# Transformer block: self-attention, cross-attention and gated feed-forward

A Trainium2 kernel in raw Bass, and a series of changes to it. Each change is traced through the code, then its result is given.

A preparation block loads the weights, splits them into high and low parts and builds identities; the attention block then runs all engines as separate streams over 32 batch items, two buffers for most names. Three plans, `FIRST`, `BODY` (looped 15 times) and `LAST`, list the jobs on the work, score and exponential PSUM banks. In each step of `BODY` one item is in cross-attention (`x`), one in self-attention (`s`) and one is being prepared (`c`). PE writes the banks, VectorE and ScalarE empty them, and GpSimd forms further bf16 parts. Semaphores order the streams: `at` turns a job's count into a threshold from a start value, a period per loop trip and, for the shared semaphores, the count of `FIRST`.

## The inputs

The reference program's inputs, by name, type and shape:

~~~text
x: float32 [32, 100, 320]
ctx_768: float32 [32, 361, 192]
L0_xattn_n1_g: float32 [320]
L0_xattn_n1_b: float32 [320]
L0_xattn_q1: float32 [320, 320]
L0_xattn_k1: float32 [320, 320]
L0_xattn_v1: float32 [320, 320]
L0_xattn_o1_w: float32 [320, 320]
L0_xattn_o1_b: float32 [320]
L0_xattn_n2_g: float32 [320]
L0_xattn_n2_b: float32 [320]
L0_xattn_q2: float32 [320, 320]
L0_xattn_k2: float32 [192, 320]
L0_xattn_v2: float32 [192, 320]
L0_xattn_o2_w: float32 [320, 320]
L0_xattn_o2_b: float32 [320]
L0_xattn_n3_g: float32 [320]
L0_xattn_n3_b: float32 [320]
L0_xattn_ff_w1: float32 [320, 2560]
L0_xattn_ff_b1: float32 [2560]
L0_xattn_ff_w2: float32 [1280, 320]
L0_xattn_ff_b2: float32 [320]
~~~

## The kernel

This version passes the check below. Parts that the changes do not touch are left out, as marked.

~~~python
from contextlib import ExitStack
import concourse.bass as bass
from concourse import mybir
F32 = mybir.dt.float32
F32R = mybir.dt.float32r
BF16 = mybir.dt.bfloat16
ALU = mybir.AluOpType
ACT = mybir.ActivationFunctionType
AX_X = mybir.AxisListType.X
B, N, D = 32, 100, 320
H, DH = 20, 16
J, C = 361, 192
FF = 1280
EPS = 1e-5
SCALE = DH ** -0.5
P = 128
U = 2
NT = B // U
SL = 6
KS = SL * DH
KM = KS + 3
JT = [(0, 120), (120, 120), (240, 121)]
JP = 362
G, HG = 4, 5
DVE_STEPS = {"first": 8, "body": 16, "last": 8}
POOL_STEPS = {"first": 21, "body": 44, "last": 23}
HB = 10
D1 = DH + 1
QH = 4
HC = H // QH
XB = [(0, 3), (3, HC)]
STEPS = {"first": [(None, None, 0), (None, 0, 1)], "body": [(0, 1, 0), (1, 0, 1)],
         "last": [(0, 1, None), (1, None, None)]}
NW = 3
EARLY = 8
NPT = 6
OF_CROSS, OF_NEXT = ("m2t", "o2x", "o2t", "o2"), ("h1", "q1", "k1", "v1", "q1t", "k1t")
def work_jobs(x, s, c):
    order = [("m1t", 0), ("m1t", 1), ("kc", 0), ("vc", 0), ("h1", 0), ("q1", 0), ("kc", 1), ("vc", 1),
             ("o1x", 0), ("o1x", 1), ("k1", 0), ("o1t", 0), ("v1", 0), ("m2t", 0), ("m2t", 1), ("o1", 0),
             ("kc", 2), ("vc", 2), ("h2", 0), ("q2", 0), ("kct", 0), ("kct", 1), ("kct", 2), ("kct", 3),
             ("q2t", 0), ("q2t", 1), ("kct", 4), ("kct", 5), ("q1t", 0), ("q1t", 1), ("o2x", 0), ("o2x", 1),
             ("k1t", 0), ("k1t", 1), ("kct", 6), ("kct", 7), ("o2t", 0), ("kct", 8), ("kct", 9), ("o2", 0)]
    whose = {kind: x if kind in OF_CROSS else c if kind in OF_NEXT else s for kind, _ in order}
    return [(kind, whose[kind], i) for kind, i in order if whose[kind] is not None]
def score_jobs(x, s, c):
    cross = [] if x is None else [(2, x, hd) for hd in range(H)]
    own = [] if s is None else [(1, s, g) for g in range(G)]
    coming = [] if s is None else [(2, s, hd) for hd in range(EARLY)]
    return own[:2] + cross[EARLY:9] + own[2:] + cross[9:] + coming
def exp_jobs(x, s, c):
    return ([] if s is None else [(1, s, g, 0) for g in range(G)]) + \
        ([] if x is None else [(2, x, g, j) for g in range(G) for j in range(3)])
def pv_jobs(x, s, c):
    return ([] if s is None else [(1, s, g) for g in range(G)]) + ([] if x is None else [(2, x, g) for g in range(G)])
class Plan:
# ... lines 57 to 64 left out
    def on_work(self, k):
        return sum(1 for b, _ in self.work_at.values() if b == k)
    def ahead(self, kind, u):
        return int(self.name == "body" and (kind in OF_NEXT or kind not in OF_CROSS and u == 0))
    def pv_before(self, job):
        i = self.exp_at[job] - NPT
        return self.pv.index(self.exp[i][:3]) + 1 if i >= 0 else 0
FIRST, BODY, LAST = Plan("first"), Plan("body"), Plan("last")
# ... lines 73 to 75 left out
def moments(plan, t):
    return [(When(plan, t), x, When(plan, t, plan.ahead("kc", s)), s, When(plan, t, plan.ahead("h1", c)), c)
            for x, s, c in STEPS[plan.name]]
# ... lines 79 to 82 left out
def build(nc, x, ctxT, n1_g, n1_b, q1, k1, v1, o1_w, o1_b, n2_g, n2_b, q2, k2, v2, o2_w, o2_b,
          n3_g, n3_b, ff_w1, ff_b1, ff_w2, ff_b2, out):
    x2_dram = nc.dram_tensor("x2_dram", [B * N, D], F32).ap()
# ... lines 86 to 88 left out
def attention_phase(nc, x, ctxT, n1_g, n1_b, qkv1, o1_w, o1_b, n2_g, n2_b, q2, k2, v2, o2_w, o2_b, x2_dram):
    with ExitStack() as ctx:
        def sb(name, shape, dt=F32):
            return ctx.enter_context(nc.sbuf_tensor(name, shape, dt))
# ... lines 93 to 95 left out
        wlo = {k: sb(f"w_{k}_lo", [P, kt, D], F32R) for k, (_, kt) in names.items()}
        vectors = {"n1_g": n1_g, "n1_b": n1_b, "n2_g": n2_g, "n2_b": n2_b, "o1_b": o1_b, "o2_b": o2_b}
        vec = {k: sb(f"{k}_rows", [N, D]) for k in vectors}
        identf = sb("identf", [P, P])
        identb = sb("identb", [P, P], BF16)
        neg_half, eps, one = sb("neg_half", [P, 1]), sb("eps", [P, 1]), sb("one", [P, 1])
        with ExitStack() as prep:
            raw = {k: prep.enter_context(nc.sbuf_tensor(f"w_{k}_raw", [P, kt, D], F32))
                   for k, (_, kt) in names.items()}
            weight_landed = {k: prep.enter_context(nc.semaphore(f"w_{k}_landed")) for k in names}
            vectors_landed = prep.enter_context(nc.semaphore("vectors_landed"))
            whi_made = prep.enter_context(nc.semaphore("whi_made"))
            ident_step = prep.enter_context(nc.semaphore("ident_step"))
            block = prep.enter_context(nc.Block())
            @block.sync
            def _(sp):
                for k, (w, kt) in names.items():
                    for p0, p1, tile, src in (rows3(w) if kt == 3 else rows2(w)):
                        sp.dma_start(raw[k][p0:p1, tile, :], src).then_inc(weight_landed[k], 16)
                for k, v in vectors.items():
                    src = v.rearrange("(a d) -> a d", a=1).broadcast_to([N, D])
                    sp.dma_start(vec[k][:], src).then_inc(vectors_landed, 16)
                sp.wait_ge(vectors_landed, 16 * len(vectors))
            @block.scalar
            def _(act):
                for k, (_, kt) in names.items():
                    act.wait_ge(weight_landed[k], 16 * (kt + 1))
                    nc.scalar.copy(whi[k][:], raw[k][:]).then_inc(whi_made, 1)
            @block.vector
            def _(dve):
                nc.vector.memset(neg_half[:], -0.5)
                nc.vector.memset(eps[:], EPS)
                nc.vector.memset(one[:], 1.0)
                for i, k in enumerate(names):
                    dve.wait_ge(whi_made, i + 1)
                    nc.vector.tensor_tensor(wlo[k][:], raw[k][:], whi[k][:].bitcast(F32), ALU.subtract)
            @block.gpsimd
            def _(pool):
                make_identity(nc, pool, identf, ident_step)
                pool.wait_ge(ident_step, 2)
                nc.gpsimd.tensor_copy(identb[:], identf[:])
        def two(name, shape, dt=F32):
            return [sb(f"{name}{u}", shape, dt) for u in range(U)]
        spacer = sb("spacer", [P, 1])
        xin = two("xin", [N, D])
        x1 = two("x1", [N, D])
        x2 = two("x2", [N, D])
        xres = two("xres", [N, D])
        h = two("h", [N, D + 64])
# ... lines 145 to 152 left out
        stack_k = two("stack_k", [N, H, SL, DH], BF16)
        rest_q = two("rest_q", [N, D])
        rest_k = two("rest_k", [N, D])
        stack_c = [sb(f"stack_c{i}", [n, H, SL, DH], BF16) for i, (_, n) in enumerate(JT)]
        rest_c = [sb(f"rest_c{i}", [n, D]) for i, (_, n) in enumerate(JT)]
        qT = two("qT", [KM, H, N], BF16)
        kT = two("kT", [KM, H, N], BF16)
        kcT = two("kcT", [KM, H, JP], BF16)
        vs = two("vs", [N, H, D1])
        vc = two("vc", [JT[2][1], 3, H, D1])
        ctx_raw = two("ctx_raw", [P, 2, J])
        ctx_hi = sb("ctx_hi", [P, 2, J], F32R)
        ctx_lo = sb("ctx_lo", [P, J], F32R)
        neg_max = two("neg_max", [N, H])
        max_rest = two("max_rest", [N, H])
        max_parts = two("max_parts", [N, H, 4], BF16)
# ... lines 169 to 171 left out
        work = [ctx.enter_context(nc.psum_tensor(f"work{i}", [P, 512], F32)) for i in range(NW)]
        score = [ctx.enter_context(nc.psum_tensor(f"score{i}", [P, 512], F32)) for i in range(2)]
        expin = [ctx.enter_context(nc.psum_tensor(f"expin{i}", [P, 512], F32)) for i in range(2)]
        attn = ctx.enter_context(nc.psum_tensor("attn", [P, 512], F32))
        PER, START, BEFORE = {}, {}, {}
        def sem(name, per, first=0):
            s = ctx.enter_context(nc.semaphore(name))
            PER[s], START[s] = per, first
            return s
        def shared(name, count):
            s = sem(name, count(BODY), 1)
            BEFORE[s] = count(FIRST)
            return s
        def start(eng, *sems):
            for s in sems:
                eng.sem_inc(s, START[s])
        def sem2(name, per, first=0):
            return [sem(f"{name}{u}", per, first) for u in range(U)]
        x_landed, ctx_landed, x2_stored = sem2("x_landed", 16), sem2("ctx_landed", 48), sem2("x2_stored", 16, 16)
        ones_set = sem("ones_set", 0)
        stats_made = sem2("stats_made", 2)
        h_made = sem2("h_made", 2)
        lo_made, o2_lo_made = sem2("lo_made", 3, 3), sem2("o2_lo_made", 1, 1)
        rest_q_made, rest_k_made, rest_c_made = sem2("rest_q_made", 2, 2), sem2("rest_k_made", 1, 1), sem2("rest_c_made", 3, 3)
        q2T_made = sem2("q2T_made", 2, 2)
        max_made = sem2("max_made", G + H, G + H)
        kcT_odd_made = sem2("kcT_odd_made", H // 4, H // 4)
        o_normed = sem2("o_normed", 4, 4)
        x1_made, x2_made = sem2("x1_made", 1, 1), sem2("x2_made", 1, 1)
        rstd_made = sem2("rstd_made", 2)
        xres_made = sem2("xres_made", 2)
        ctx_split = sem2("ctx_split", 1)
        stack_q_made, stack_k_made, stack_c_made = sem2("stack_q_made", 2), sem2("stack_k_made", 1), sem2("stack_c_made", 3)
        parts_made = sem2("parts_made", 4)
        hi_made, o2_hi_made = sem2("hi_made", 3), sem2("o2_hi_made", 1)
        p0_q_made, p0_k_made, p0_c_made = sem2("p0_q_made", 2), sem2("p0_k_made", 1), sem2("p0_c_made", 3)
        mT_made = sem2("mT_made", 4, 4)
        pv_copied = sem2("pv_copied", 2, 2)
        v_made, vc_made = sem2("v_made", 1, 1), sem2("vc_made", 3, 3)
        q1T_made, kT_made = sem2("q1T_made", 2, 2), sem2("kT_made", 2, 2)
        kcT_made = sem2("kcT_made", H // 4, H // 4)
        probs_made = shared("probs_made", lambda plan: len(plan.exp))
        work_ready = [shared(f"work_ready{k}", lambda plan: plan.on_work(k)) for k in range(NW)]
        score_ready = [shared(f"score_ready{k}", lambda plan: len(plan.score) // 2) for k in range(2)]
        exp_ready = [shared(f"exp_ready{k}", lambda plan: len(plan.exp) // 2) for k in range(2)]
        pv_made = shared("pv_made", lambda plan: len(plan.pv))
        dve_step = shared("dve_step", lambda plan: DVE_STEPS[plan.name])
        pool_step = shared("pool_step", lambda plan: POOL_STEPS[plan.name])
        def at(w, s, n):
            if s not in BEFORE:
                return w.t * PER[s] + (w.ahead * PER[s] + START[s] + n)
            if w.plan is FIRST:
                return START[s] + n
            return w.t * PER[s] + (START[s] + BEFORE[s] + n)
# ... lines 226 to 240 left out
        def wbank16(w, job):
            return wbank(w, job)[:, :].bitcast(BF16)
        def filled(w, job):
            k, n = w.plan.work_at[job]
            return work_ready[k], at(w, work_ready[k], n + 1)
# ... lines 246 to 256 left out
        def _(sp):
# ... lines 258 to 268 left out
            with sp.Fori(0, NT - 1) as t:
# ... lines 270 to 276 left out
                for u in range(U):
                    sp.wait_ge(x2_made[u], at(now, x2_made[u], 1))
                    sp.dma_start(x2_dram[t * U + u], x2[u][:]).then_inc(x2_stored[u], 16)
            now = When(LAST, NT - 1)
# ... lines 281 to 286 left out
        def _(pe):
# ... lines 288 to 303 left out
            def project(w, job, u, weight, n, halves=(0, 1)):
                dst, a, b = wbank(w, job)[0:N, 0:D], t_hi[u], t_lo[u]
                highs, lows = (hi_made[u], lo_made[u]) if n else (o2_hi_made[u], o2_lo_made[u])
                if 0 in halves:
                    fill(w, job)
                    pe.wait_ge(highs, at(w, highs, n or 1))
                    pe.matmul(dst, a[:, 0, :], whi[weight][:, 0, :], start=True, stop=False)
                    pe.matmul(dst, a[:, 0, :], wlo[weight][:, 0, :], start=False, stop=False)
                    pe.matmul(dst, a[:, 1, :], whi[weight][:, 1, :], start=False, stop=False)
                    pe.matmul(dst, a[:, 1, :], wlo[weight][:, 1, :], start=False, stop=False)
                if 1 in halves:
                    pe.wait_ge(lows, at(w, lows, n or 1))
                    pe.matmul(dst, b[:, 0, :], whi[weight][:, 0, :], start=False, stop=False)
                    pe.matmul(dst, b[:, 1, :], whi[weight][:, 1, :], start=False, stop=False)
                    pe.matmul(dst, a[:, 2, :], whi[weight][:, 2, :], start=False, stop=False)
                    done(w, pe.matmul(dst, a[:, 2, :], wlo[weight][:, 2, :], start=False, stop=True), job)
# ... lines 320 to 339 left out
            def transpose_context_stack(w, u, i):
                job = ("kct", u, i)
                fill(w, job)
                for k in range(2):
                    for jt, (j0, n) in enumerate(JT):
                        src = stack_c[jt][:, 2 * i + k].rearrange("p s d -> p (s d)")
                        mm = pe.transpose(wbank16(w, job)[0:KS, k * JP + j0:k * JP + j0 + n], src, identb[0:n, 0:n])
                done(w, mm, job)
# ... lines 348 to 371 left out
            def transpose_max(w, a, u):
                for i in range(2):
                    job = (f"m{a}t", u, i)
                    fill(w, job)
                    pe.wait_ge(parts_made[u], at(w, parts_made[u], (a - 1) * 2 + i + 1))
                    for k in range(HB):
                        mm = pe.transpose(wbank16(w, job)[KS:KM, k * N:(k + 1) * N], max_parts[u][:, i * HB + k, 0:3],
                                          identb[0:N, 0:N])
                    done(w, mm, job)
            def scores_for_exp(w, a, u, g, jt):
                e = w.plan.exp_at[a, u, g, jt]
                pe.wait_ge(probs_made, at(w, probs_made, max(e - 1, 0)))
                pe.wait_ge(mT_made[u], at(w, mT_made[u], (a - 1) * 2 + (g * HG + HG - 1) // HB + 1))
                j0, n = JT[jt] if a == 2 else (0, N)
                keys = kcT if a == 2 else kT
# ... lines 387 to 391 left out
            def times_v(w, a, u, g):
                if g == 0:
                    if a == 1:
                        pe.wait_ge(v_made[u], at(w, v_made[u], 1))
                    else:
                        pe.wait_ge(vc_made[u], at(w, vc_made[u], 3))
                tiles = range(3) if a == 2 else range(1)
                pe.wait_ge(probs_made, at(w, probs_made, w.plan.exp_at[a, u, g, tiles[-1]] + 1))
                for some in (range(QH), range(QH, HG)):
                    for jt in tiles:
# ... lines 402 to 410 left out
            def transpose_outputs(w, a, u):
                pe.wait_ge(pv_copied[u], at(w, pv_copied[u], a))
                for i, (c0, c1) in enumerate(XB):
                    job = (f"o{a}x", u, i)
# ... lines 415 to 419 left out
            def step(now, x, then, s, after, c):
                def cross(first, end):
                    for hd in range(first, end if x is not None else first):
                        cross_scores(now, x, hd)
                def early(first, end):
                    for hd in range(first, end if s is not None else first):
                        pe.wait_ge(q2T_made[s], at(then, q2T_made[s], 1))
                        cross_scores(then, s, hd)
                if x is not None:
                    pe.wait_ge(q2T_made[x], at(now, q2T_made[x], 2))
                def own_scores(first, end):
                    for g in range(first, end if s is not None else first):
                        pe.wait_ge(q1T_made[s], at(then, q1T_made[s], g // 2 + 1))
                        pe.wait_ge(kT_made[s], at(then, kT_made[s], g // 2 + 1))
                        self_scores(then, s, g)
                def context_stacks(first, end):
                    for i in range(first, end if s is not None else first):
                        pe.wait_ge(stack_c_made[s], at(then, stack_c_made[s], 3))
                        transpose_context_stack(then, s, i)
                own_scores(0, 2)
                cross(EARLY, 9)
                own_scores(2, 4)
                cross(9, 11)
                if s is not None:
                    transpose_max(then, 1, s)
                cross(11, 12)
                if s is not None:
                    project_context(then, s, 0, "kc")
                cross(12, 13)
# ... lines 449 to 458 left out
                if s is not None:
                    pe.wait_ge(pv_copied[s], at(then, pv_copied[s], 0))
                    times_v(then, 1, s, 0)
                    scores_for_exp(then, 1, s, 2, 0)
# ... lines 463 to 485 left out
                if s is not None:
                    pe.wait_ge(o_normed[s], at(then, o_normed[s], 2))
                    transpose_features(then, ("o1t", s, 0), s)
                if c is not None:
# ... lines 490 to 498 left out
                if x is not None:
                    scores_for_exp(now, 2, x, 0, 2)
                    scores_for_exp(now, 2, x, 1, 0)
                    if s is not None:
                        pe.wait_ge(pv_copied[s], at(then, pv_copied[s], 1))
                    else:
                        pe.wait_ge(pv_copied[1 - x], at(now, pv_copied[1 - x], 2))
                    times_v(now, 2, x, 0)
                    scores_for_exp(now, 2, x, 1, 1)
# ... lines 508 to 548 left out
                if x is not None:
                    pe.wait_ge(o_normed[x], at(now, o_normed[x], 4))
                    transpose_features(now, ("o2t", x, 0), x)
                context_stacks(8, 9)
                early(4, 6)
                context_stacks(9, 10)
                early(6, 7)
                if x is not None:
                    project(now, ("o2", x, 0), x, "o2", None)
                early(7, 8)
            start(pe, *work_ready, *score_ready, *exp_ready, pv_made)
            pe.wait_ge(ones_set, 3 * U + 1)
            for m in moments(FIRST, 0):
                step(*m)
            for job in FIRST.work[-NW:]:
                pe.wait_ge(*emptied(When(FIRST, 0), job))
            with pe.Fori(0, NT - 1) as t:
                for m in moments(BODY, t):
# ... lines 567 to 570 left out
        def _(dve):
            links = [0]
            def link(w, ins):
                links[0] += 1
                ins.then_inc(dve_step, 1)
                dve.wait_ge(dve_step, at(w, dve_step, links[0]))
            def centre(w, u, a, src):
                link(w, nc.vector.bn_stats(stats[u][:], src[:]))
# ... lines 579 to 590 left out
            def lows(w, job, u, n):
# ... lines 592 to 596 left out
                nc.vector.tensor_tensor(t_lo[u][:], v[:, 0:2, :], t_hi[u][:, 0:2, :].bitcast(F32),
                                        ALU.subtract).then_inc(made, 1)
            def rest(w, job, n, first, dst, made):
                nc.vector.tensor_tensor(heads(dst[:]), heads(wbank(w, job)[0:n, 0:D]), first,
                                        ALU.subtract).then_inc(made, 1)
            def rest_q_of(w, kind, u, n):
                dve.wait_ge(p0_q_made[u], at(w, p0_q_made[u], n))
                rest(w, (kind, u, 0), N, stack_q[u][:, :, 0, :], rest_q[u], rest_q_made[u])
            def rest_c_of(w, u, i):
                dve.wait_ge(p0_c_made[u], at(w, p0_c_made[u], i + 1))
                rest(w, ("kc", u, i), JT[i][1], stack_c[i][:, :, 0, :], rest_c[i], rest_c_made[u])
            def copy_q(w, kind, u):
                for i in range(2):
                    job = (kind, u, i)
                    dve.wait_ge(*filled(w, job))
                    nc.vector.tensor_copy(qT[u][0:KS, i * HB:(i + 1) * HB, :],
                                          wbank16(w, job)[0:KS, 0:HB * N].rearrange("p (h n) -> p h n", h=HB))\
                        .then_inc(q2T_made[u], 1)
            def maxima(w, a, u, i):
                k, n = w.plan.score_at[a, u, i]
                dve.wait_ge(score_ready[k], at(w, score_ready[k], n + 1))
                if a == 1:
                    dst, src = neg_max[u][:, i * HG:(i + 1) * HG], \
                        score[k][0:N, 0:HG * N].rearrange("p (h j) -> p h j", h=HG)
                else:
                    dst, src = neg_max[u][:, i:i + 1], score[k][0:N, 0:J]
                nc.vector.tensor_reduce(dst, src, AX_X, ALU.max, negate=True).then_inc(max_made[u], 1)
            def divide(w, a, u):
                for i, (c0, c1) in enumerate(XB):
# ... lines 626 to 634 left out
                    nc.vector.tensor_tensor(heads(h[u][:, h0 * DH:h1 * DH]), o[:, :, 0:DH], r,
                                            ALU.mult).then_inc(o_normed[u], 1)
            def add_residual(w, a, u, dst, made):
                job = (f"o{a}", u, 0)
                dve.wait_ge(*filled(w, job))
                dve.wait_ge(xres_made[u], at(w, xres_made[u], a))
                nc.vector.tensor_tensor(dst[:], wbank(w, job)[0:N, 0:D], xres[u][:], ALU.add).then_inc(made, 1)
            def copy_context(w, u, i):
                job = ("kct", u, i)
                dve.wait_ge(*filled(w, job))
                nc.vector.tensor_copy(kcT[u][0:KS, 2 * i:2 * i + 2, 0:J],
                                      wbank16(w, job)[0:KS, 0:2 * JP].rearrange("p (h j) -> p h j", h=2)[:, :, 0:J])\
                    .then_inc(kcT_odd_made[u], 1)
            def step(now, x, then, s, after, c):
                def early_maxima(first, end):
                    for hd in range(first, end if s is not None else first):
                        maxima(then, 2, s, hd)
                def own_maxima(first, end):
                    for g in range(first, end if s is not None else first):
                        maxima(then, 1, s, g)
                def cross_maxima(first, end):
                    for hd in range(first, end if x is not None else first):
                        maxima(now, 2, x, hd)
                own_maxima(0, 2)
                cross_maxima(EARLY, 9)
                own_maxima(2, 4)
                cross_maxima(9, 11)
                cross_maxima(11, 12)
                if c is not None:
                    dve.wait_ge(x_landed[c], at(after, x_landed[c], 16))
                    centre(after, c, 1, xin[c])
                cross_maxima(12, 13)
                if s is not None:
# ... lines 668 to 687 left out
                if s is not None:
                    add_residual(then, 1, s, x1[s], x1_made[s])
                    dve.wait_ge(x1_made[s], at(then, x1_made[s], 1))
                    centre(then, s, 2, x1[s])
                    rest_c_of(then, s, 2)
                    normalise(then, s, 2)
                    lows(then, ("h2", s, 0), s, 3)
                    rest_q_of(then, "q2", s, 2)
                    copy_context(then, s, 1)
                    copy_context(then, s, 3)
                    copy_q(then, "q2t", s)
                    copy_context(then, s, 5)
                if x is not None:
                    divide(now, 2, x)
                early_maxima(0, 4)
                if s is not None:
                    copy_context(then, s, 7)
                if x is not None:
                    lows(now, ("o2t", x, 0), x, None)
                early_maxima(4, 6)
                if s is not None:
                    copy_context(then, s, 9)
                early_maxima(6, 7)
                if x is not None:
                    dve.wait_ge(x2_stored[x], at(now, x2_stored[x], 0))
                    add_residual(now, 2, x, x2[x], x2_made[x])
                early_maxima(7, 8)
            start(dve, dve_step, *kcT_odd_made, *lo_made, *o2_lo_made, *rest_q_made, *rest_k_made, *rest_c_made, *q2T_made, *max_made,
                  *o_normed, *x1_made, *x2_made)
            nc.vector.memset(attn[:, :], 0.0).then_inc(ones_set, 1)
            for u in range(U):
                nc.vector.memset(kT[u][KS:KM, :, :], 1.0).then_inc(ones_set, 1)
                nc.vector.memset(kcT[u][KS:KM, :, :], 1.0).then_inc(ones_set, 1)
                nc.vector.memset(vs[u][:, :, DH:D1], 1.0)
                nc.vector.memset(vc[u][:, :, :, DH:D1], 1.0).then_inc(ones_set, 1)
            for m in moments(FIRST, 0):
                step(*m)
            assert links[0] == DVE_STEPS["first"], links
            links[0] = 0
            with dve.Fori(0, NT - 1) as t:
                for m in moments(BODY, t):
# ... lines 729 to 734 left out
        def _(act):
            def high(w, job, u, made):
                act.wait_ge(*filled(w, job))
                nc.scalar.copy(t_hi[u][:], wbank(w, job)[:, 0:3 * N].rearrange("p (k n) -> p k n", k=3))\
                    .then_inc(made, 1)
            def first_q(w, kind, u):
                job = (kind, u, 0)
                act.wait_ge(*filled(w, job))
                src = wbank(w, job)[0:N, 0:D]
                nc.scalar.copy(q_slots(stack_q[u], "last"), heads(src))
                nc.scalar.copy(q_slots(stack_q[u], 0), repeated(src, N, 2)).then_inc(p0_q_made[u], 1)
            def first_k(w, job, n, stack, made):
                act.wait_ge(*filled(w, job))
                nc.scalar.copy(k_slots(stack, 0), repeated(wbank(w, job)[0:n, 0:D], n, 3)).then_inc(made, 1)
            def copy_v(w, job, n, dst, made):
                act.wait_ge(*filled(w, job))
                nc.scalar.copy(dst[:, :, 0:DH], heads(wbank(w, job)[0:n, 0:D])).then_inc(made, 1)
            def context_parts(w, u, i):
                n = JT[i][1]
                first_k(w, ("kc", u, i), n, stack_c[i], p0_c_made[u])
                copy_v(w, ("vc", u, i), n, vc[u][0:n, i], vc_made[u])
            def exponentials(w, a, u, g, jt):
                e = w.plan.exp_at[a, u, g, jt]
                n = JT[jt][1] if a == 2 else N
                act.wait_ge(exp_ready[e % 2], at(w, exp_ready[e % 2], e // 2 + 1))
                act.wait_ge(pv_made, at(w, pv_made, w.plan.pv_before((a, u, g, jt))))
                nc.scalar.activation(probs[e % NPT][0:n, :], expin[e % 2][0:n, 0:HG * N], ACT.Exp,
                                     scale=SCALE).then_inc(probs_made, 1)
            def copy_product(w, a, u):
                act.wait_ge(pv_made, at(w, pv_made, w.plan.pv.index((a, u, G - 1)) + 1))
                nc.scalar.copy(pv[u][:], attn[:, 0:HC * N]).then_inc(pv_copied[u], 1)
            def copy_max(w, a, u):
                for i in range(2):
                    job = (f"m{a}t", u, i)
                    act.wait_ge(*filled(w, job))
                    nc.scalar.copy(qT[u][KS:KM, i * HB:(i + 1) * HB, :],
                                          wbank16(w, job)[KS:KM, 0:HB * N].rearrange("p (h n) -> p h n", h=HB))\
                        .then_inc(mT_made[u], 1)
            def copy_stack(w, kind, u, dst, made):
                for i in range(2):
                    job = (kind, u, i)
                    act.wait_ge(*filled(w, job))
                    nc.scalar.copy(dst[0:KS, i * HB:(i + 1) * HB, :],
                                   wbank16(w, job)[0:KS, 0:HB * N].rearrange("p (h n) -> p h n", h=HB))\
                        .then_inc(made, 1)
            def copy_context(w, u, i):
                job = ("kct", u, i)
                act.wait_ge(*filled(w, job))
                nc.scalar.copy(kcT[u][0:KS, 2 * i:2 * i + 2, 0:J],
                               wbank16(w, job)[0:KS, 0:2 * JP].rearrange("p (h j) -> p h j", h=2)[:, :, 0:J])\
                    .then_inc(kcT_made[u], 1)
            def step(now, x, then, s, after, c):
                def cross_exponentials(*tiles):
                    for g, jt in tiles if x is not None else ():
                        exponentials(now, 2, x, g, jt)
                if s is not None:
                    copy_max(then, 1, s)
                    context_parts(then, s, 0)
                    exponentials(then, 1, s, 0, 0)
                    exponentials(then, 1, s, 1, 0)
                if c is not None:
                    high(after, ("h1", c, 0), c, hi_made[c])
                if s is not None:
                    exponentials(then, 1, s, 2, 0)
                    exponentials(then, 1, s, 3, 0)
                if c is not None:
                    first_q(after, "q1", c)
                if s is not None:
                    copy_product(then, 1, s)
                    context_parts(then, s, 1)
                if c is not None:
                    first_k(after, ("k1", c, 0), N, stack_k[c], p0_k_made[c])
                if s is not None:
                    high(then, ("o1t", s, 0), s, hi_made[s])
                if c is not None:
                    copy_v(after, ("v1", c, 0), N, vs[c], v_made[c])
                if x is not None:
                    copy_max(now, 2, x)
                cross_exponentials((0, 0), (0, 1))
                if s is not None:
                    context_parts(then, s, 2)
                cross_exponentials((0, 2), (1, 0), (1, 1), (1, 2))
                if s is not None:
                    high(then, ("h2", s, 0), s, hi_made[s])
                cross_exponentials((2, 0), (2, 1))
                if s is not None:
                    first_q(then, "q2", s)
                cross_exponentials((2, 2))
                if s is not None:
                    copy_context(then, s, 0)
                cross_exponentials((3, 0))
                if s is not None:
                    copy_context(then, s, 2)
                cross_exponentials((3, 1), (3, 2))
                if s is not None:
                    copy_context(then, s, 4)
                if x is not None:
                    copy_product(now, 2, x)
                if c is not None:
                    copy_stack(after, "q1t", c, qT[c], q1T_made[c])
                    copy_stack(after, "k1t", c, kT[c], kT_made[c])
                if s is not None:
                    copy_context(then, s, 6)
                if x is not None:
                    high(now, ("o2t", x, 0), x, o2_hi_made[x])
                if s is not None:
                    copy_context(then, s, 8)
            start(act, probs_made, *pv_copied, *v_made, *vc_made, *q1T_made, *mT_made, *kT_made, *kcT_made)
            for m in moments(FIRST, 0):
                step(*m)
            with act.Fori(0, NT - 1) as t:
                for m in moments(BODY, t):
                    step(*m)
            for m in moments(LAST, NT - 1):
                step(*m)
        @block.gpsimd
        def _(pool):
            links = [0]
            def link(w, ins):
                links[0] += 1
                ins.then_inc(pool_step, 1)
                pool.wait_ge(pool_step, at(w, pool_step, links[0]))
            def inverse_deviation(w, u, a):
                pool.wait_ge(stats_made[u], at(w, stats_made[u], a))
                link(w, nc.gpsimd.tensor_tensor(var_eps[u][:], mv[u][:, 1:2], eps[0:N, :], ALU.add))
                nc.gpsimd.tensor_tensor(rstd[u][:], var_eps[u][:], neg_half[0:N, :], ALU.pow)\
                    .then_inc(rstd_made[u], 1)
            def residual(w, u, a, src):
                nc.gpsimd.tensor_tensor(xres[u][:], src[:], vec[f"o{a}_b"][:], ALU.add).then_inc(xres_made[u], 1)
            def split_context(w, after, u):
                pool.wait_ge(ctx_landed[u], at(after, ctx_landed[u], 48))
                link(w, nc.gpsimd.tensor_tensor(ctx_hi[:], ctx_raw[u][:], one[:].unsqueeze(2).broadcast_to([P, 2, J]),
                                                ALU.mult))
                link(w, nc.gpsimd.tensor_tensor(ctx_hi[64:P, 1, :], ctx_raw[u][64:P, 1, :],
                                                ctx_hi[64:P, 1, :].bitcast(F32), ALU.subtract))
                nc.gpsimd.tensor_tensor(ctx_lo[:], ctx_raw[u][:, 0, :], ctx_hi[:, 0, :].bitcast(F32),
                                        ALU.subtract).then_inc(ctx_split[u], 1)
            def more_parts(w, slots, stack, rest, n, made):
                link(w, nc.gpsimd.tensor_tensor(slots(stack, 1), repeated(rest[:], n, 2),
                                                one[0:n, :].unsqueeze(2).unsqueeze(3).broadcast_to([n, H, 2, DH]), ALU.mult))
                second = 1 if slots is q_slots else 3
                nc.gpsimd.tensor_tensor(slots(stack, 2), heads(rest[:]), stack[:, :, second, :], ALU.subtract)\
                    .then_inc(made, 1)
            def more_parts_q(w, u, n):
                pool.wait_ge(rest_q_made[u], at(w, rest_q_made[u], n))
                more_parts(w, q_slots, stack_q[u], rest_q[u], N, stack_q_made[u])
            def more_parts_c(w, u, i):
                pool.wait_ge(rest_c_made[u], at(w, rest_c_made[u], i + 1))
                more_parts(w, k_slots, stack_c[i], rest_c[i], JT[i][1], stack_c_made[u])
            def split_maxima(w, a, u, i):
                pool.wait_ge(max_made[u], at(w, max_made[u], (i + 1) * 2 if a == 1 else G + (i + 1) * HB))
                c = slice(i * HB, (i + 1) * HB)
                ones = one[0:N, :].broadcast_to([N, HB])
# ... lines 888 to 890 left out
                link(w, nc.gpsimd.tensor_tensor(parts[:, :, 1], r, ones, ALU.mult))
                nc.gpsimd.tensor_tensor(parts[:, :, 2], r, parts[:, :, 1], ALU.subtract).then_inc(parts_made[u], 1)
            def step(now, x, then, s, after, c):
                if s is not None:
                    for i in range(2):
                        split_maxima(then, 1, s, i)
                if c is not None:
                    inverse_deviation(after, c, 1)
                if s is not None:
                    more_parts_c(then, s, 0)
                if x is not None:
                    split_maxima(now, 2, x, 0)
                if c is not None:
                    more_parts_q(after, c, 1)
                if x is not None:
                    split_maxima(now, 2, x, 1)
                if s is not None:
                    pool.wait_ge(x2_made[s], at(then, x2_made[s], 0))
                    residual(then, s, 1, xin[s])
                    more_parts_c(then, s, 1)
                    inverse_deviation(then, s, 2)
                    residual(then, s, 2, x1[s])
                    more_parts_c(then, s, 2)
                    more_parts_q(then, s, 2)
                if c is not None:
                    pool.wait_ge(rest_k_made[c], at(after, rest_k_made[c], 1))
                    more_parts(after, k_slots, stack_k[c], rest_k[c], N, stack_k_made[c])
                    if s is not None:
                        pool.wait_ge(*filled(then, ("vc", s, 2)))
                    split_context(now, after, c)
# ... lines 921 to 932 left out
def make_identity(nc, pool, ident, step):
    nc.gpsimd.memset(ident[:], 0.0).then_inc(step, 1)
    pool.wait_ge(step, 1)
    nc.gpsimd.affine_select(out=ident[:], in_=ident[:], compare_op=ALU.not_equal, fill=1.0, base=0,
                            pattern=[[-1, P]], channel_multiplier=1).then_inc(step, 1)
TT = 5
NF = B * N // (P * TT)
FT = FF // P
W = TT * P // 2
FV_STEPS, FP_STEPS = 2 * TT, TT
def feed_forward_phase(nc, x2, n3_g, n3_b, ff_w1, ff_b1, ff_w2, ff_b2, out):
    with ExitStack() as ctx:
        def sb(name, shape, dt=F32):
            return ctx.enter_context(nc.sbuf_tensor(name, shape, dt))
# ... lines 947 to 953 left out
        CB = 640
        with ExitStack() as prep:
            NB1 = 2 * FF // CB
            raw = [prep.enter_context(nc.sbuf_tensor(f"w1_raw{i}", [P, 3, CB], F32)) for i in range(NB1)]
            w2_raw = [prep.enter_context(nc.sbuf_tensor(f"w2_raw{i}", [P, FT // 2, D], F32)) for i in range(2)]
            w1_landed = [prep.enter_context(nc.semaphore(f"w1_landed{i}")) for i in range(NB1)]
            w2_landed = [prep.enter_context(nc.semaphore(f"w2_landed{i}")) for i in range(2)]
            vectors_landed = prep.enter_context(nc.semaphore("vectors3_landed"))
            w_hi_made = prep.enter_context(nc.semaphore("w_hi_made"))
            ident_step = prep.enter_context(nc.semaphore("ident3_step"))
# ... lines 964 to 980 left out
            def _(act):
                for i in range(NB1):
                    act.wait_ge(w1_landed[i], 64)
                    nc.scalar.copy(w1_hi[:, :, i * CB:(i + 1) * CB], raw[i][:]).then_inc(w_hi_made, 1)
                for i in range(2):
                    act.wait_ge(w2_landed[i], 16)
                    c = slice(i * (FT // 2), (i + 1) * (FT // 2))
                    nc.scalar.copy(w2_hi[:, c, :], w2_raw[i][:]).then_inc(w_hi_made, 1)
            @block.vector
            def _(dve):
                nc.vector.memset(neg_half[:], -0.5)
                nc.vector.memset(eps[:], EPS)
                for i in range(NB1):
                    dve.wait_ge(w_hi_made, i + 1)
                    c = slice(i * CB, (i + 1) * CB)
                    nc.vector.tensor_tensor(w1_lo[:, :, c], raw[i][:], w1_hi[:, :, c].bitcast(F32),
                                            ALU.subtract)
                for i in range(2):
                    dve.wait_ge(w_hi_made, NB1 + i + 1)
                    c = slice(i * (FT // 2), (i + 1) * (FT // 2))
                    nc.vector.tensor_tensor(w2_lo[:, c, :], w2_raw[i][:], w2_hi[:, c, :].bitcast(F32), ALU.subtract)
            @block.gpsimd
            def _(pool):
                make_identity(nc, pool, identf, ident_step)
# ... lines 1005 to 1019 left out
        turn = [ctx.enter_context(nc.psum_tensor(f"turn{i}", [P, 512], F32)) for i in range(2)]
        ps_a = [ctx.enter_context(nc.psum_tensor(f"ps_a{i}", [P, 512], F32)) for i in range(2)]
        ps_g = [ctx.enter_context(nc.psum_tensor(f"ps_g{i}", [P, 512], F32)) for i in range(2)]
        ps_y = [ctx.enter_context(nc.psum_tensor(f"ps_y{i}", [P, 512], F32)) for i in range(2)]
        PER, START = {}, {}
        def sem(name, per, first=0):
            s = ctx.enter_context(nc.semaphore(name))
            PER[s], START[s] = per, first
            return s
        def start(eng, *sems):
            for s in sems:
                eng.sem_inc(s, START[s])
        def at(t, s, n):
            assert n > 0 or START[s] > 0, s
            return t * PER[s] + (START[s] + n)
        NU = 2 * FT
# ... lines 1036 to 1184 left out
            def high(t, i):
                act.wait_ge(turned, at(t, turned, i + 1))
                nc.scalar.copy(t_hi[:, :, i * P:(i + 1) * P],
                               turn[i % 2][:, 0:3 * P].rearrange("p (k n) -> p k n", k=3)).then_inc(hi_made, 1)
# ... lines 1189 to 1232 left out
_P = "L0_xattn_"
_WEIGHTS = ["n1_g", "n1_b", "q1", "k1", "v1", "o1_w", "o1_b", "n2_g", "n2_b", "q2", "k2", "v2", "o2_w", "o2_b",
            "n3_g", "n3_b", "ff_w1", "ff_b1", "ff_w2", "ff_b2"]
def kernel(**inputs):
# ... lines 1237 to 1244 left out
    args = [nc.dram_tensor(f"in_{name}", a.shape, mybir.dt.from_np(a.dtype), kind="ExternalInput").ap()
            for name, a in arrays.items()]
    out = nc.dram_tensor("out_0", (B, N, D), F32, kind="ExternalOutput").ap()
# ... lines 1248 to 1251 left out
~~~

## The check

Each version is built for the chip and then run in the instruction-level simulator with its race detector on. The run must end, and the outputs must be finite and agree with the reference within bounds. A version can fail by a data race (a PSUM bank conflict among them), a semaphore race, a deadlock, NaN or inf, wrong values, a read of memory that it has not written, or a refusal by the build. The simulator fills memory that was never written with NaN and refuses most reads of bytes that still belong to an earlier tile.

## Change 1, to the kernel above

~~~diff
--- before.py
+++ after.py
@@ -99,6 +99,12 @@
         identf = sb("identf", [P, P])
         identb = sb("identb", [P, P], BF16)
         neg_half, eps, one = sb("neg_half", [P, 1]), sb("eps", [P, 1]), sb("one", [P, 1])
+        def two(name, shape, dt=F32):
+            return [sb(f"{name}{u}", shape, dt) for u in range(U)]
+        kT = two("kT", [KM, H, N], BF16)
+        kcT = two("kcT", [KM, H, JP], BF16)
+        vs = two("vs", [N, H, D1])
+        vc = two("vc", [JT[2][1], 3, H, D1])
         with ExitStack() as prep:
             raw = {k: prep.enter_context(nc.sbuf_tensor(f"w_{k}_raw", [P, kt, D], F32))
                    for k, (_, kt) in names.items()}
@@ -126,6 +132,10 @@
                 nc.vector.memset(neg_half[:], -0.5)
                 nc.vector.memset(eps[:], EPS)
                 nc.vector.memset(one[:], 1.0)
+                for u in range(U):
+                    nc.vector.memset(vs[u][:, :, DH:D1], 1.0)
+                    nc.vector.memset(vc[u][:, :, :, DH:D1], 1.0)
+                    nc.vector.memset(kT[u][KS:KM, :, :], 1.0)
                 for i, k in enumerate(names):
                     dve.wait_ge(whi_made, i + 1)
                     nc.vector.tensor_tensor(wlo[k][:], raw[k][:], whi[k][:].bitcast(F32), ALU.subtract)
@@ -133,9 +143,10 @@
             def _(pool):
                 make_identity(nc, pool, identf, ident_step)
                 pool.wait_ge(ident_step, 2)
-                nc.gpsimd.tensor_copy(identb[:], identf[:])
-        def two(name, shape, dt=F32):
-            return [sb(f"{name}{u}", shape, dt) for u in range(U)]
+                nc.gpsimd.tensor_copy(identb[:], identf[:]).then_inc(ident_step, 1)
+                pool.wait_ge(ident_step, 3)
+                for u in range(U):
+                    nc.gpsimd.memset(kcT[u][KS:KM, :, :], 1.0)
         spacer = sb("spacer", [P, 1])
         xin = two("xin", [N, D])
         x1 = two("x1", [N, D])
@@ -156,10 +167,6 @@
         stack_c = [sb(f"stack_c{i}", [n, H, SL, DH], BF16) for i, (_, n) in enumerate(JT)]
         rest_c = [sb(f"rest_c{i}", [n, D]) for i, (_, n) in enumerate(JT)]
         qT = two("qT", [KM, H, N], BF16)
-        kT = two("kT", [KM, H, N], BF16)
-        kcT = two("kcT", [KM, H, JP], BF16)
-        vs = two("vs", [N, H, D1])
-        vc = two("vc", [JT[2][1], 3, H, D1])
         ctx_raw = two("ctx_raw", [P, 2, J])
         ctx_hi = sb("ctx_hi", [P, 2, J], F32R)
         ctx_lo = sb("ctx_lo", [P, J], F32R)
@@ -188,7 +195,7 @@
         def sem2(name, per, first=0):
             return [sem(f"{name}{u}", per, first) for u in range(U)]
         x_landed, ctx_landed, x2_stored = sem2("x_landed", 16), sem2("ctx_landed", 48), sem2("x2_stored", 16, 16)
-        ones_set = sem("ones_set", 0)
+        attn_cleared = sem("attn_cleared", 0)
         stats_made = sem2("stats_made", 2)
         h_made = sem2("h_made", 2)
         lo_made, o2_lo_made = sem2("lo_made", 3, 3), sem2("o2_lo_made", 1, 1)
@@ -557,7 +564,7 @@
                     project(now, ("o2", x, 0), x, "o2", None)
                 early(7, 8)
             start(pe, *work_ready, *score_ready, *exp_ready, pv_made)
-            pe.wait_ge(ones_set, 3 * U + 1)
+            pe.wait_ge(attn_cleared, 1)
             for m in moments(FIRST, 0):
                 step(*m)
             for job in FIRST.work[-NW:]:
@@ -714,12 +721,7 @@
                 early_maxima(7, 8)
             start(dve, dve_step, *kcT_odd_made, *lo_made, *o2_lo_made, *rest_q_made, *rest_k_made, *rest_c_made, *q2T_made, *max_made,
                   *o_normed, *x1_made, *x2_made)
-            nc.vector.memset(attn[:, :], 0.0).then_inc(ones_set, 1)
-            for u in range(U):
-                nc.vector.memset(kT[u][KS:KM, :, :], 1.0).then_inc(ones_set, 1)
-                nc.vector.memset(kcT[u][KS:KM, :, :], 1.0).then_inc(ones_set, 1)
-                nc.vector.memset(vs[u][:, :, DH:D1], 1.0)
-                nc.vector.memset(vc[u][:, :, :, DH:D1], 1.0).then_inc(ones_set, 1)
+            nc.vector.memset(attn[:, :], 0.0).then_inc(attn_cleared, 1)
             for m in moments(FIRST, 0):
                 step(*m)
             assert links[0] == DVE_STEPS["first"], links
~~~

The change allocates `kT`, `kcT`, `vs` and `vc` before the preparation scope, fills their ones there on the Vector and GpSimd engines, and replaces `ones_set` with `attn_cleared`, which covers only the memset of `attn`. Two things are to be checked: whether the four buffers share no bytes with the `raw` tensors live beside them, and whether every fill of ones completes before its first reader in the attention block.

`sb` enters the four buffers on `ctx` before `prep` opens, and `raw` is entered on `prep` afterwards, so both sets hold their bytes at once. Per partition `kT` takes 2 x 4,000 bytes, `kcT` 2 x 14,480, `vs` 2 x 1,360 and `vc` 2 x 4,080: 47,840. `raw`, `whi` and `wlo` take at most 30,720 each, vectors and identities under 9,000. That fits the 208 KiB of the Trainium skill's page "SBUF — State Buffer", with no byte shared.

The fills carry no increment, but later increments of the same engines stand behind them. VectorE clears `attn` after its fills in a strict FIFO, and PE awaits that before any step. `scores_for_exp`, which reads the ones of `kcT`, waits for `mT_made`; behind that stands `parts_made`, which GpSimd raises after its fills, each core in order. On GpSimd `make_identity` brings `ident_step` to 2 and the `identb` copy to 3, so `pool.wait_ge(ident_step, 3)` holds the `kcT` memsets until that copy completes; the skill's "GPSIMD Engine Reference" says consecutive instructions do not order its cores. Both memsets cover partitions 96–98. Later copies write only rows `0:KS` or columns `0:DH`, so the ones stay. The single memset of `attn` meets `pe.wait_ge(attn_cleared, 1)`.

Verdict: it passes the check.

Result: the version passed the check.

## Change 2, on top of change 1

This one passes the check and is taken as given; later changes start from it.

~~~diff
--- before.py
+++ after.py
@@ -200,7 +200,7 @@
         h_made = sem2("h_made", 2)
         lo_made, o2_lo_made = sem2("lo_made", 3, 3), sem2("o2_lo_made", 1, 1)
         rest_q_made, rest_k_made, rest_c_made = sem2("rest_q_made", 2, 2), sem2("rest_k_made", 1, 1), sem2("rest_c_made", 3, 3)
-        q2T_made = sem2("q2T_made", 2, 2)
+        q1T_made, q2T_made = sem2("q1T_made", 2, 2), sem2("q2T_made", 2, 2)
         max_made = sem2("max_made", G + H, G + H)
         kcT_odd_made = sem2("kcT_odd_made", H // 4, H // 4)
         o_normed = sem2("o_normed", 4, 4)
@@ -215,7 +215,7 @@
         mT_made = sem2("mT_made", 4, 4)
         pv_copied = sem2("pv_copied", 2, 2)
         v_made, vc_made = sem2("v_made", 1, 1), sem2("vc_made", 3, 3)
-        q1T_made, kT_made = sem2("q1T_made", 2, 2), sem2("kT_made", 2, 2)
+        kT_made = sem2("kT_made", 2, 2)
         kcT_made = sem2("kcT_made", H // 4, H // 4)
         probs_made = shared("probs_made", lambda plan: len(plan.exp))
         work_ready = [shared(f"work_ready{k}", lambda plan: plan.on_work(k)) for k in range(NW)]
@@ -612,13 +612,13 @@
             def rest_c_of(w, u, i):
                 dve.wait_ge(p0_c_made[u], at(w, p0_c_made[u], i + 1))
                 rest(w, ("kc", u, i), JT[i][1], stack_c[i][:, :, 0, :], rest_c[i], rest_c_made[u])
-            def copy_q(w, kind, u):
+            def copy_q(w, kind, u, made):
                 for i in range(2):
                     job = (kind, u, i)
                     dve.wait_ge(*filled(w, job))
                     nc.vector.tensor_copy(qT[u][0:KS, i * HB:(i + 1) * HB, :],
                                           wbank16(w, job)[0:KS, 0:HB * N].rearrange("p (h n) -> p h n", h=HB))\
-                        .then_inc(q2T_made[u], 1)
+                        .then_inc(made, 1)
             def maxima(w, a, u, i):
                 k, n = w.plan.score_at[a, u, i]
                 dve.wait_ge(score_ready[k], at(w, score_ready[k], n + 1))
@@ -702,8 +702,10 @@
                     rest_q_of(then, "q2", s, 2)
                     copy_context(then, s, 1)
                     copy_context(then, s, 3)
-                    copy_q(then, "q2t", s)
+                    copy_q(then, "q2t", s, q2T_made[s])
                     copy_context(then, s, 5)
+                if c is not None:
+                    copy_q(after, "q1t", c, q1T_made[c])
                 if x is not None:
                     divide(now, 2, x)
                 early_maxima(0, 4)
@@ -719,8 +721,8 @@
                     dve.wait_ge(x2_stored[x], at(now, x2_stored[x], 0))
                     add_residual(now, 2, x, x2[x], x2_made[x])
                 early_maxima(7, 8)
-            start(dve, dve_step, *kcT_odd_made, *lo_made, *o2_lo_made, *rest_q_made, *rest_k_made, *rest_c_made, *q2T_made, *max_made,
-                  *o_normed, *x1_made, *x2_made)
+            start(dve, dve_step, *kcT_odd_made, *lo_made, *o2_lo_made, *rest_q_made, *rest_k_made, *rest_c_made,
+                  *q1T_made, *q2T_made, *max_made, *o_normed, *x1_made, *x2_made)
             nc.vector.memset(attn[:, :], 0.0).then_inc(attn_cleared, 1)
             for m in moments(FIRST, 0):
                 step(*m)
@@ -833,7 +835,6 @@
                 if x is not None:
                     copy_product(now, 2, x)
                 if c is not None:
-                    copy_stack(after, "q1t", c, qT[c], q1T_made[c])
                     copy_stack(after, "k1t", c, kT[c], kT_made[c])
                 if s is not None:
                     copy_context(then, s, 6)
@@ -841,7 +842,7 @@
                     high(now, ("o2t", x, 0), x, o2_hi_made[x])
                 if s is not None:
                     copy_context(then, s, 8)
-            start(act, probs_made, *pv_copied, *v_made, *vc_made, *q1T_made, *mT_made, *kT_made, *kcT_made)
+            start(act, probs_made, *pv_copied, *v_made, *vc_made, *mT_made, *kT_made, *kcT_made)
             for m in moments(FIRST, 0):
                 step(*m)
             with act.Fori(0, NT - 1) as t:
~~~

## Change 3, on top of change 2

~~~diff
--- before.py
+++ after.py
@@ -835,6 +835,7 @@
                 if x is not None:
                     copy_product(now, 2, x)
                 if c is not None:
+                    copy_stack(after, "q1t", c, qT[c], q1T_made[c])
                     copy_stack(after, "k1t", c, kT[c], kT_made[c])
                 if s is not None:
                     copy_context(then, s, 6)
@@ -842,7 +843,7 @@
                     high(now, ("o2t", x, 0), x, o2_hi_made[x])
                 if s is not None:
                     copy_context(then, s, 8)
-            start(act, probs_made, *pv_copied, *v_made, *vc_made, *mT_made, *kT_made, *kcT_made)
+            start(act, probs_made, *pv_copied, *v_made, *vc_made, *q1T_made, *mT_made, *kT_made, *kcT_made)
             for m in moments(FIRST, 0):
                 step(*m)
             with act.Fori(0, NT - 1) as t:
~~~

The change adds a ScalarE `copy_stack` of `q1t` into `qT[c]` and a ScalarE start of `q1T_made`, while VectorE keeps its own `copy_q` and start. Two things are to be checked: whether the total increments of `q1T_made` match the period and start that `at` assumes, and whether both engines' accesses to `qT[c]` and the `q1t` work bank are ordered against each other and PE.

`sem2("q1T_made", 2, 2)` promises a start of 2 and two increments per trip. VectorE and ScalarE now each run `start` on it, giving 4, and each copies both halves, giving 4 per trip. In `FIRST`, PE's `own_scores` waits for 2 + 1 and 2 + 2, which the two starts alone satisfy. The counts do not match, so that wait no longer holds PE for any copy.

`copy_q` on VectorE and `copy_stack` on ScalarE both wait on `filled` for the same job `("q1t", c, i)`: one semaphore, one threshold. Once PE's transposes raise it, both may read rows 0–95 of that work bank and both write the same half of `qT[c]`. Neither engine waits for the other's copy, so nothing orders the two reads. The Trainium skill's page "PSUM — Partial Sum Buffer" counts two engines reading one bank and quadrant as a collision.

The first step of `FIRST` has `c` = 0 and no `s`. It therefore makes these copies before any `own_scores`, and the unordered reads of the `q1t` bank are met before that wait: a data race.

Verdict: it fails with a data race.

Result: the version failed with a data race.

~~~text
PsumBankConflict: PSUM bank conflict (core 0): Activation READ(work1) and the earlier DVE READ(work1) both use PSUM bank 1, partitions 0-31, and nothing orders them: the earlier instruction is DVE instruction #29 and engine Activation is only synchronized with DVE instructions through #27. Two engines may not access one 2048-byte PSUM bank within the same 32-partition quadrant at the same time, reads included and whether or not their bytes overlap (here partitions 0-95 on DVE and 0-95 on Activation): the bank is one single-ported RAM per partition and the hardware does not arbitrate. On trn2 the NEFF runs to completion and NRT reports TRAINIUM_NC_ERROR_TYPE_PSUM_COLLISION (NRT_EXEC_COMPLETED_WITH_ERR, code 1004), a colliding read can return corrupted data and a colliding Activation or DVE write is mostly dropped; measured for every pairing of a PE write, an Activation read or write and a DVE read or write in one block, clean across quadrants and across banks. Order the two with a semaphore wait, or put them on different banks. (neuron-cc's scheduler fences such pairs, in a pass concourse does not run; Tile serializes the accesses to each PSUM bank.)
[cut]
~~~

## Change 4, on top of change 2

~~~diff
--- before.py
+++ after.py
@@ -32,7 +32,7 @@
 STEPS = {"first": [(None, None, 0), (None, 0, 1)], "body": [(0, 1, 0), (1, 0, 1)],
          "last": [(0, 1, None), (1, None, None)]}
 NW = 3
-EARLY = 8
+EARLY = 10
 NPT = 6
 OF_CROSS, OF_NEXT = ("m2t", "o2x", "o2t", "o2"), ("h1", "q1", "k1", "v1", "q1t", "k1t")
 def work_jobs(x, s, c):
@@ -47,7 +47,7 @@
     cross = [] if x is None else [(2, x, hd) for hd in range(H)]
     own = [] if s is None else [(1, s, g) for g in range(G)]
     coming = [] if s is None else [(2, s, hd) for hd in range(EARLY)]
-    return own[:2] + cross[EARLY:9] + own[2:] + cross[9:] + coming
+    return own[:2] + cross[EARLY:10] + own[2:] + cross[10:] + coming
 def exp_jobs(x, s, c):
     return ([] if s is None else [(1, s, g, 0) for g in range(G)]) + \
         ([] if x is None else [(2, x, g, j) for g in range(G) for j in range(3)])
@@ -444,9 +444,9 @@
                         pe.wait_ge(stack_c_made[s], at(then, stack_c_made[s], 3))
                         transpose_context_stack(then, s, i)
                 own_scores(0, 2)
-                cross(EARLY, 9)
+                cross(EARLY, 10)
                 own_scores(2, 4)
-                cross(9, 11)
+                cross(10, 11)
                 if s is not None:
                     transpose_max(then, 1, s)
                 cross(11, 12)
@@ -562,7 +562,7 @@
                 early(6, 7)
                 if x is not None:
                     project(now, ("o2", x, 0), x, "o2", None)
-                early(7, 8)
+                early(7, 10)
             start(pe, *work_ready, *score_ready, *exp_ready, pv_made)
             pe.wait_ge(attn_cleared, 1)
             for m in moments(FIRST, 0):
@@ -663,9 +663,9 @@
                     for hd in range(first, end if x is not None else first):
                         maxima(now, 2, x, hd)
                 own_maxima(0, 2)
-                cross_maxima(EARLY, 9)
+                cross_maxima(EARLY, 10)
                 own_maxima(2, 4)
-                cross_maxima(9, 11)
+                cross_maxima(10, 11)
                 cross_maxima(11, 12)
                 if c is not None:
                     dve.wait_ge(x_landed[c], at(after, x_landed[c], 16))
@@ -720,7 +720,7 @@
                 if x is not None:
                     dve.wait_ge(x2_stored[x], at(now, x2_stored[x], 0))
                     add_residual(now, 2, x, x2[x], x2_made[x])
-                early_maxima(7, 8)
+                early_maxima(7, 10)
             start(dve, dve_step, *kcT_odd_made, *lo_made, *o2_lo_made, *rest_q_made, *rest_k_made, *rest_c_made,
                   *q1T_made, *q2T_made, *max_made, *o_normed, *x1_made, *x2_made)
             nc.vector.memset(attn[:, :], 0.0).then_inc(attn_cleared, 1)
~~~

The change raises `EARLY` from 8 to 10, so cross-attention heads 8 and 9 are scored and reduced a step sooner, with `score_jobs` and both engines' loops adjusted. Two things are to be checked: whether the `qT` and `kcT` data for heads 8 and 9 is written before `early(7, 10)` reads it, and whether each bank's fills in every plan match the counts given to `score_ready`.

`copy_q` with `i` = 0 writes heads 0–9 of `qT[s]` and gives the first `q2T_made` increment, the one `early` awaits. Heads 8 and 9 of `kcT` come from `copy_context(then, s, 4)` on ScalarE. Where `x` exists, `project` waits before `early(7, 10)` for `o2_hi_made`, raised by a `high` behind that copy in ScalarE's strict FIFO. In `FIRST`, ScalarE copies jobs `kct` 4, `k1t` 0, `k1t` 1, `kct` 6 and `kct` 8 in turn. Five jobs on `NW = 3` banks make two share one, and PE may refill that bank only after a copy that is `kct` 4's or follows it. Both heads are written first.

`FIRST` has 4 own and 10 coming scores: 14, seven per bank. `BODY` has twice 4 + 10 + 10: 48, 24 per bank. After `FIRST` each `score_ready` stands at 1 + 7 = 8, and the first `BODY` wait on a bank is 1 + 7 + 1 = 9, so it needs a new fill. `cross(EARLY, 10)` and `cross_maxima(EARLY, 10)` are both empty, and `early(7, 10)` and `early_maxima(7, 10)` both take three heads. Fills and reductions agree.

Verdict: it passes the check.

Result: the version passed the check.

## Change 5, on top of change 2

~~~diff
--- before.py
+++ after.py
@@ -32,7 +32,7 @@
 STEPS = {"first": [(None, None, 0), (None, 0, 1)], "body": [(0, 1, 0), (1, 0, 1)],
          "last": [(0, 1, None), (1, None, None)]}
 NW = 3
-EARLY = 8
+EARLY = 9
 NPT = 6
 OF_CROSS, OF_NEXT = ("m2t", "o2x", "o2t", "o2"), ("h1", "q1", "k1", "v1", "q1t", "k1t")
 def work_jobs(x, s, c):
@@ -47,7 +47,7 @@
     cross = [] if x is None else [(2, x, hd) for hd in range(H)]
     own = [] if s is None else [(1, s, g) for g in range(G)]
     coming = [] if s is None else [(2, s, hd) for hd in range(EARLY)]
-    return own[:2] + cross[EARLY:9] + own[2:] + cross[9:] + coming
+    return own[:2] + cross[EARLY:10] + own[2:] + cross[10:] + coming
 def exp_jobs(x, s, c):
     return ([] if s is None else [(1, s, g, 0) for g in range(G)]) + \
         ([] if x is None else [(2, x, g, j) for g in range(G) for j in range(3)])
@@ -444,9 +444,9 @@
                         pe.wait_ge(stack_c_made[s], at(then, stack_c_made[s], 3))
                         transpose_context_stack(then, s, i)
                 own_scores(0, 2)
-                cross(EARLY, 9)
+                cross(EARLY, 10)
                 own_scores(2, 4)
-                cross(9, 11)
+                cross(10, 11)
                 if s is not None:
                     transpose_max(then, 1, s)
                 cross(11, 12)
@@ -562,7 +562,7 @@
                 early(6, 7)
                 if x is not None:
                     project(now, ("o2", x, 0), x, "o2", None)
-                early(7, 8)
+                early(7, 9)
             start(pe, *work_ready, *score_ready, *exp_ready, pv_made)
             pe.wait_ge(attn_cleared, 1)
             for m in moments(FIRST, 0):
@@ -663,9 +663,9 @@
                     for hd in range(first, end if x is not None else first):
                         maxima(now, 2, x, hd)
                 own_maxima(0, 2)
-                cross_maxima(EARLY, 9)
+                cross_maxima(EARLY, 10)
                 own_maxima(2, 4)
-                cross_maxima(9, 11)
+                cross_maxima(10, 11)
                 cross_maxima(11, 12)
                 if c is not None:
                     dve.wait_ge(x_landed[c], at(after, x_landed[c], 16))
@@ -720,7 +720,7 @@
                 if x is not None:
                     dve.wait_ge(x2_stored[x], at(now, x2_stored[x], 0))
                     add_residual(now, 2, x, x2[x], x2_made[x])
-                early_maxima(7, 8)
+                early_maxima(7, 9)
             start(dve, dve_step, *kcT_odd_made, *lo_made, *o2_lo_made, *rest_q_made, *rest_k_made, *rest_c_made,
                   *q1T_made, *q2T_made, *max_made, *o_normed, *x1_made, *x2_made)
             nc.vector.memset(attn[:, :], 0.0).then_inc(attn_cleared, 1)
~~~

The change raises `EARLY` from 8 to 9, so cross-attention head 8 is scored and reduced one step sooner, with `score_jobs` and both engines' loops adjusted. Two things are to be checked: whether the number of score jobs each bank receives in `FIRST` equals the `len(plan.score) // 2` that `score_ready` assumes, and whether head 8's part of `qT` and `kcT` is written before `early(7, 9)` reads it.

Only the second step of `FIRST`, `(None, 0, 1)`, has an `s`, and no step has an `x`. Its score jobs are 4 own and 9 coming: 13. Taken in turn, `score0` gets 7 and `score1` gets 6, while `len(plan.score) // 2` records 6 for both. So `BEFORE[score_ready[0]]` is 6, although that semaphore stands at 1 + 7 = 8 when `FIRST` ends.

The first job of `BODY` is group 0 of `s` = 1 on `score0`, with `n` = 0. `at` gives 0 x 24 + 1 + 6 + 1 = 8, already reached. VectorE's `own_maxima(0, 2)` therefore starts reducing `score0` without waiting for PE's `own_scores(0, 2)` to fill it. PE cannot be waiting for this reduction, because it is the consumer of that very fill. PE's write and VectorE's read of `score0` are unordered.

Head 8 of `qT` lies in the first half that `copy_q` writes, which `early` awaits, and head 8 of `kcT` comes from `copy_context(then, s, 4)`. Neither decides: the miscounted bank races whatever head 8 holds.

Verdict: it fails with a data race.

Result: the version failed with a data race.

~~~text
PsumBankConflict: PSUM bank conflict (core 0): PE WRITE(score0) and the earlier DVE READ(score0) both use PSUM bank 3, partitions 0-31, and nothing orders them: the earlier instruction is DVE instruction #83 and engine PE is only synchronized with DVE instructions through #81. Two engines may not access one 2048-byte PSUM bank within the same 32-partition quadrant at the same time, reads included and whether or not their bytes overlap (here partitions 0-99 on DVE and 0-99 on PE): the bank is one single-ported RAM per partition and the hardware does not arbitrate. On trn2 the NEFF runs to completion and NRT reports TRAINIUM_NC_ERROR_TYPE_PSUM_COLLISION (NRT_EXEC_COMPLETED_WITH_ERR, code 1004), a colliding read can return corrupted data and a colliding Activation or DVE write is mostly dropped; measured for every pairing of a PE write, an Activation read or write and a DVE read or write in one block, clean across quadrants and across banks. Order the two with a semaphore wait, or put them on different banks. (neuron-cc's scheduler fences such pairs, in a pass concourse does not run; Tile serializes the accesses to each PSUM bank.)
[cut]
~~~
